# A change to a kernel

A Trainium2 kernel in raw Bass. Each change is traced through the code before it is run; then its result is given, and at the end why.

## The inputs

From the reference program:

~~~python
kernel_name = 'mk_gps_d2_gnn_r8_1b6e70'
~~~

The reference program's inputs, by name, type and shape:

~~~text
x: float32 [2500, 256]
src: int32 [42500]
dst: int32 [42500]
edge_type_8: int32 [42500]
L0_gnn_basis: float32 [4, 256, 256]
L0_gnn_comp: float32 [8, 4]
L0_gnn_loop_weight: float32 [256, 256]
L0_gnn_bias_param: float32 [256]
L0_mix_Wqkv: float32 [768, 256]
L0_mix_bqkv: float32 [768]
L0_mix_Wproj: float32 [256, 256]
L0_mix_bproj: float32 [256]
L0_mix_temperature: float32 [1, 8, 1, 1]
L0_ffn_gate_w: float32 [256, 8]
L0_ffn_gate_b: float32 [8]
L0_ffn_W1: float32 [8, 256, 512]
L0_ffn_b1: float32 [8, 512]
L0_ffn_W2: float32 [8, 512, 256]
L0_ffn_b2: float32 [8, 256]
L1_gnn_W: float32 [8, 256, 64]
L1_gnn_a: float32 [8, 128]
L1_gnn_Wo: float32 [512, 256]
L1_gnn_bo: float32 [256]
L1_mix_Wq: float32 [256, 256]
L1_mix_Wkv: float32 [512, 256]
L1_mix_Wproj: float32 [256, 256]
L1_mix_bproj: float32 [256]
L1_ffn_Wr: float32 [256, 8]
L1_ffn_br: float32 [8]
L1_ffn_W1: float32 [8, 256, 256]
L1_ffn_b1: float32 [8, 256]
L1_ffn_g1: float32 [8, 256]
L1_ffn_be1: float32 [8, 256]
L1_ffn_m1: float32 [8, 256]
L1_ffn_v1: float32 [8, 256]
L1_ffn_W2: float32 [8, 256, 256]
L1_ffn_b2: float32 [8, 256]
L1_ffn_g2: float32 [8, 256]
L1_ffn_be2: float32 [8, 256]
L1_ffn_m2: float32 [8, 256]
L1_ffn_v2: float32 [8, 256]
L1_ffn_Wo: float32 [8, 256, 256]
L1_ffn_bo: float32 [8, 256]
~~~

## The kernel

This version passes the check below. Parts that the changes do not touch are left out, as marked.

~~~python
from contextlib import ExitStack, contextmanager
import concourse.bass as bass
from concourse import mybir
F32 = mybir.dt.float32
F16 = mybir.dt.float16
I32 = mybir.dt.int32
ALU = mybir.AluOpType
ACT = mybir.ActivationFunctionType
AX = mybir.AxisListType.X
ds = bass.ds
P = 128
N = 2500
T = -(-N // P)
NP = T * P
LAST = N - (T - 1) * P
D = 256
K = D // P
E = 42500
EP, EC = 125, 340
# ... lines 20 to 22 left out
CB = EC // T
PC = 10
PW = PC + PC % 2
SC = CB - PC
H = 8
DH = D // H
SUP = 2
UN = 6
BATCH = 4
NBATCH = -(-((E + T * (P - 1)) // P) // BATCH)
# ... lines 33 to 40 left out
WIDTH = [(SUP if NARROW_AT.index(s) % 2 else 1) if s in NARROW_AT else BATCH for s in range(NBATCH)]
CLASS_AT = {BATCH: 0, SUP: QUADS, 1: QUADS + PAIRED}
FIRST_COLUMN = [(CLASS_AT[w] + WIDTH[:s].count(w)) * BATCH for s, w in enumerate(WIDTH)]
# ... lines 44 to 54 left out
        self.eng, self.sem, self.base, self.k = eng, sem, 0, 0
    def inc(self, ins):
        ins.then_inc(self.sem, 1)
        self.k += 1
# ... lines 59 to 74 left out
def tensors(nc, ctx):
    def sb(name, shape, dt=F32):
        return ctx.enter_context(nc.sbuf_tensor(name, shape, dt))
    def ps(name, shape, dt=F32):
        return ctx.enter_context(nc.psum_tensor(name, shape, dt))
    sems = []
    def sem(name):
        sems.append(nc.alloc_semaphore(name))
        return sems[-1]
# ... lines 84 to 88 left out
def layernorm_stats(dve, link, st, stats, mean, var, taken=False):
# ... lines 90 to 99 left out
    link(dve.scalar_tensor_tensor(out=s[:, :, 3], in0=s[:, :, 0], scalar=0.25, in1=s[:, :, 0], op0=ALU.mult, op1=ALU.mult))
    link(dve.tensor_tensor(var[:, :], var[:, :], s[:, :, 3], ALU.add))
XR = 4
MARK = 49152.0
SPREAD = 32 + T
# ... lines 105 to 107 left out
TILES_AT = 5
SQ_AT = 12
PUTS = 4
# ... lines 111 to 113 left out
        sb, ps, sem = tensors(nc, ctx)
# ... lines 115 to 135 left out
        before = sb("before", [P, P], F16)
# ... lines 137 to 156 left out
        spread = sb("spread", [SPREAD, T, EP], F16)
# ... lines 158 to 168 left out
        mean = sb("mean", [P, T])
        sd = sb("sd", [P, T])
        rstd = sb("rstd", [P, T])
        xn = sb("xn", [P, 3, D])
        xT = sb("xT", [P, XR, D])
# ... lines 174 to 181 left out
        p_c = ps("p_c", [P, 512])
# ... lines 183 to 187 left out
        p_h = (p_lv[:, 0], p_lv[:, 1], p_qk[:, 0], p_qk[:, 1])
        x_cleared = sem("x_cleared")
        x_in = [sem(f"x_in{g}") for g in range(NG)]
        w_in = sem("w_in")
# ... lines 192 to 195 left out
        rstd_ready = sem("rstd_ready")
        centered = sem("centered")
        xn_ready = sem("xn_ready")
        transposed = sem("transposed")
        xT_ready = sem("xT_ready")
# ... lines 201 to 239 left out
        h_ready = sem("h_ready")
        h_copied = sem("h_copied")
# ... lines 242 to 574 left out
            def deviation(lo, hi, n):
                act.wait_ge(var_ready, n)
                nc.scalar.activation(sd[:, lo:hi], sd[:, lo:hi], ACT.Sqrt).then_inc(sd_ready, 1)
# ... lines 578 to 632 left out
            def turn(t):
                pe.wait_ge(xn_ready, t + 1)
                if t >= 2:
                    pe.wait_ge(xT_ready, t - 1)
                for k in range(K):
                    last = pe.transpose(p_x[:, t % 2, k * P:(k + 1) * P], xn[:, t % 3, k * P:(k + 1) * P], st.ident[:, :])
                last.then_inc(transposed, 1)
# ... lines 640 to 750 left out
        sb, ps, sem = tensors(nc, ctx)
# ... lines 752 to 761 left out
        qT = sb("qT0", [P, 2, 2, 4 * P], BF16)
# ... lines 763 to 770 left out
        p_kv = ps("p_kv", [P, 512])
# ... lines 772 to 906 left out
            def key_features(n):
                dve.wait_ge(kx_ready, 2 * (n + 1))
                if n >= 3:
                    dve.wait_ge(kf_used, n - 2)
                dve.wait_ge(kn_ready, n + 1)
                pair = kx[:, n % 3].rearrange("p i t c -> p (i t) c")
                mate = p_kx[:, n % 2].rearrange("p i t c -> p (i t) c")
                b = mate.ap
                shifts = bass.AP(mate.tensor, mate.offset + 1, [b[0], [48, 4], [1, SHIFTS], [1, DH]])
                dve.tensor_tensor(kf[:, n % 3].rearrange("p i t (j e) -> p (i t) j e", e=DH),
                                  pair[:, :, 0:DH].unsqueeze(2).broadcast_to([P, 4, SHIFTS, DH]), shifts, ALU.mult).then_inc(kf_ready, 1)
                dve.tensor_tensor(pair[:, :, DH:DH + DH // 2], pair[:, :, 0:DH // 2], mate[:, :, 0:DH // 2],
                                  ALU.mult).then_inc(kf_ready, 1)
# ... lines 920 to 946 left out
            def query_features(q, c, i):
                n = CH * q + c
                dve.wait_ge(sel_ready, 12 * q + 2 + 2 * c + i + 1)
                dve.wait_ge(a_ready, 2 * q + i + 1)
                if n >= 3:
                    dve.wait_ge(y_done, n - 2)
                dve.tensor_tensor(fT[:, n % 3, i], a_sb[:, q % 2, i], p_sel[:, i], ALU.mult).then_inc(f_ready, 1)
# ... lines 954 to 1036 left out
            def take_kv(p):
                act.wait_ge(kf_used, HG * (p + 1))
                if p:
                    act.wait_ge(kvs_ready, 3 * p)
                for i in range(2):
                    r = slice(64 * i, 64 * i + DH + 1)
                    nc.scalar.copy(kvT[r, 0:FQ], p_kv[r, :]).then_inc(kvT_ready, 1)
                    nc.scalar.copy(kvT[r, FQ:], p_y[r, 0:FL]).then_inc(kvT_ready, 1)
# ... lines 1045 to 1050 left out
            def take_q(q):
                act.wait_ge(q_turned, q + 1)
                nc.scalar.copy(qT[0:3 * DH, q % 2], p_qT[0:3 * DH]).then_inc(qT_ready, 1)
# ... lines 1054 to 1205 left out
HS = HID0 // P
BT = 4
NBLK = T // BT
NCH = 2 * T
NBM = (2 * NP + NE * (P - 1)) // P
SETS = ((0, 4), (4, 8), (8, 12), (12, 16), (16, 18), (18, 20))
# ... lines 1212 to 1217 left out
        sb, ps, sem = tensors(nc, ctx)
# ... lines 1219 to 1221 left out
        mean = sb("mean_m", [P, T])
        sd = sb("sd_m", [P, T])
        rstd = sb("rstd_m", [P, T])
        xn = sb("xn_m", [P, T * D])
        xT = sb("xT_m", [P, 2, 2 * D])
        p_t = ps("p_t0", [P, 2, 512])
# ... lines 1228 to 1238 left out
        xn_ready = sem("xn_ready0")
        xn_kept = sem("xn_kept0")
        x_turned = sem("x_turned0")
        xT_ready = sem("xT_ready0")
# ... lines 1243 to 1254 left out
            def measure(t):
                dve.wait_ge(o_used, t + 1)
                link.inc(dve.bn_stats(st.stats[:, t * 6:(t + 1) * 6], st.x[:, t * D:(t + 1) * D]))
# ... lines 1258 to 1270 left out
            def invert(n):
                lo, hi = SETS[n]
                dve.wait_ge(sd_ready, n + 1)
                link(dve.reciprocal(rstd[:, lo:hi], sd[:, lo:hi]))
            def norm(t):
                dve.tensor_scalar(xn[:, t * D:(t + 1) * D], st.x[:, t * D:(t + 1) * D], mean[:, t:t + 1], rstd[:, t:t + 1],
                                  ALU.subtract, ALU.mult).then_inc(xn_ready, 1)
# ... lines 1278 to 1314 left out
            def deviation(n):
                lo, hi = SETS[n]
                act.wait_ge(var_ready, n + 1)
                nc.scalar.activation(sd[:, lo:hi], sd[:, lo:hi], ACT.Sqrt).then_inc(sd_ready, 1)
            def take_x(q):
                act.wait_ge(x_turned, q + 1)
                if q > 1:
                    act.wait_ge(gated, 2 * (q - 1))
                nc.scalar.copy(xT[:, q % 2], p_x[:, q % 2]).then_inc(xT_ready, 1)
# ... lines 1324 to 1346 left out
            def turn(t):
                pe.wait_ge(a_ready, t + 1)
                if t >= 2:
                    pe.wait_ge(aT_ready, t - 1)
                for k in range(K):
                    last = pe.transpose(p_t[:, t % 2, k * P:(k + 1) * P], a[:, t % 3, k * P:(k + 1) * P], st.ident[:, :])
                last.then_inc(transposed, 1)
# ... lines 1354 to 1395 left out
        sb, ps, sem = tensors(nc, ctx)
# ... lines 1397 to 1405 left out
        ones = sb("ones_m", [P, P])
# ... lines 1407 to 1423 left out
        hi = sb("hi_m", [P, NCH], F16)
        lo = sb("lo_m", [P, NCH], F16)
        lo_hot = sb("lo_hot_m", [P, NCH // CP, P, CP], F16)
        hi_val = sb("hi_val_m", [P, NCH // CP, NBM, CP], F16)
        after = sb("after_m", [1, NBM, NE])
# ... lines 1429 to 1549 left out
HF = H * HID1
def moe0(nc, io, st):
    RX = 6
    RY = 4
    with ExitStack() as ctx:
        sb, ps, sem = tensors(nc, ctx)
        xg = sb("xg", [P, RX, D])
        xT = sb("xT_g", [P, 2, D])
# ... lines 1558 to 1563 left out
        p_h = ps("p_hg", [P, 2, 512])
# ... lines 1565 to 1567 left out
        xT_ready = sem("xT_ready_g")
        h_ready = sem("h_ready_g")
# ... lines 1570 to 1627 left out
        def _(act):
            def take_x(k):
                act.wait_ge(x_turned, k + 1)
                if k > 1:
                    act.wait_ge(h_ready, k - 1)
                nc.scalar.copy(xT[:, k % 2], p_x[:, k % 2, 0:D]).then_inc(xT_ready, 1)
            def gelu(k):
# ... lines 1635 to 1638 left out
                for s in range(HS):
                    last = nc.scalar.activation(hT[:, k % 2, s * P:(s + 1) * P], p_h[:, k % 2, s * P:(s + 1) * P], ACT.Gelu,
                                                bias=st.b1_all[:, ds(e * HS + s, 1)])
# ... lines 1642 to 1649 left out
        def _(pe):
# ... lines 1651 to 1657 left out
            def first(k):
# ... lines 1659 to 1666 left out
                last.then_inc(h_ready, 1)
# ... lines 1668 to 1685 left out
ROW1 = HF + H
# ... lines 1687 to 1696 stand in the diff
        stats = sb("stats1", [P, T * 6])
# ... lines 1698 to 1716 stand in the diff
        ones = sb("ones1", [2 * H, P])
        span = sb("span1", [P, H])
        widest = sb("widest1", [P, 1])
# ... lines 1720 to 1730 stand in the diff
        came_back = [sem(f"came_back{r}") for r in range(RB)]
        x_added = sem("x_added1")
        xn_ready = sem("xn_ready1")
        transposed = sem("transposed1")
# ... lines 1735 to 1748 stand in the diff
        diag_ready = sem("diag_ready1")
        spread = sem("spread1")
# ... lines 1751 to 1753 left out
        place_stored = sem("place_stored1")
# ... lines 1755 to 1762 stand in the diff
                sp.dma_start(st.d_table[c * P:c * P + n, :], place[0:n, c]).then_inc(place_stored, 16)
            for t in range(T):
                sp.wait_ge(h_copied, t + 1)
                sp.wait_ge(s_taken, t + 1)
                sp.dma_start(st.g_table[t * P:(t + 1) * P, :], row[:, t % 2]).then_inc(row_stored[t % 2], 16)
            for u in range(2):
                sp.wait_ge(row_stored[u], 16 * (T // 2))
            sp.wait_ge(place_stored, 48)
        @block.gpsimd
        def _(pool):
            def clear(t):
                pool.memset(st.acc[:, t * ROW1:(t + 1) * ROW1], 0.0).then_inc(acc_cleared, 1)
            for t in range(T):
                if t >= RB:
                    pool.wait_ge(x_added, t - RB + 1)
                for n in range(2):
                    at = n * T + t
                    pool.indirect_dma_start(back[:, t % RB, n], None, st.y_table,
                                            bass.IndirectOffsetOnAxis(ap=st.pair_slot[:, at:at + 1], axis=0)).then_inc(came_back[t % RB], 16)
# ... lines 1782 to 1785 left out
        def _(dve):
            link = Link(dve, dv)
            def add_back(t):
                x = st.x[:, t * D:(t + 1) * D]
                dve.wait_ge(came_back[t % RB], 32 * (t // RB + 1))
                link(dve.scalar_tensor_tensor(out=x, in0=back[:, t % RB, 0], scalar=st.weight[:, 0, t:t + 1], in1=x, op0=ALU.mult, op1=ALU.add))
                link(dve.scalar_tensor_tensor(out=x, in0=back[:, t % RB, 1], scalar=st.weight[:, 1, t:t + 1], in1=x, op0=ALU.mult, op1=ALU.add))
                dve.sem_inc(x_added, 1)
                link.inc(dve.bn_stats(stats[:, t * 6:(t + 1) * 6], x))
            def measure(lo, hi):
                s = stats[:, lo * 6:hi * 6].rearrange("p (t c) -> p t c", c=6)
                m, v = mean[:, lo:hi], sd[:, lo:hi]
                dve.wait_ge(dv, link.base + link.k)
                link.inc(dve.tensor_tensor(m, s[:, :, 1], s[:, :, 4], ALU.add))
                link.inc(dve.tensor_tensor(s[:, :, 0], s[:, :, 1], s[:, :, 4], ALU.subtract))
                link(dve.tensor_tensor(v, s[:, :, 2], s[:, :, 5], ALU.add))
                link.inc(dve.tensor_scalar(m, m, 0.5, None, ALU.mult))
                link.inc(dve.tensor_scalar(v, v, 1.0 / D, LN_EPS, ALU.mult, ALU.add))
                link(dve.scalar_tensor_tensor(out=s[:, :, 3], in0=s[:, :, 0], scalar=0.25, in1=s[:, :, 0], op0=ALU.mult, op1=ALU.mult))
                link(dve.tensor_tensor(v, v, s[:, :, 3], ALU.add))
                dve.sem_inc(var_ready, 1)
            def invert(n):
# ... lines 1808 to 1879 stand in the diff
            link(dve.tensor_reduce(widest[:, :], span[:, :], AX, ALU.max))
# ... lines 1881 to 1884 left out
        def _(act):
            act.wait_ge(place_turned, 1)
            for c in range(3):
                n = min(P, NSLOT - c * P)
                last = nc.scalar.copy(place[0:n, c], p_c[0:n, 0, c * P:(c + 1) * P])
            last.then_inc(place_ready, 1)
            def deviation(n):
# ... lines 1892 to 1968 stand in the diff
    NS = 3
    HALF = ROW1 // 2
    NC = 2 * H
    EX = BATCH * NC
# ... lines 1973 to 1978 stand in the diff
        sb, ps, sem = tensors(nc, ctx)
# ... lines 1980 to 1983 left out
        where = sb("where_g", [P, NR, BATCH, P], BF16)
        ohT = sb("ohT_g", [P, NR, BATCH, P], BF16)
        parts = sb("parts_g", [P, T, 3, NC], BF16)
        node = sb("node_g", [P, NR, BATCH, 3, NC], BF16)
        n_sb = sb("n_g", [P, 2, BATCH, NC])
        score = sb("score_g", [P, 2, BATCH, H])
        z = sb("z_g", [P, T, H])
        rows_z = sb("rows_z", [P, RZ, H])
# ... lines 1992 to 1999 stand in the diff
        z_stored = sem("z_stored")
# ... lines 2001 to 2010 left out
        where_in = [sem(f"where_in{r}") for r in range(NR)]
# ... lines 2012 to 2019 left out
        msg_ready = sem("msg_ready")
# ... lines 2021 to 2026 stand in the diff
            def gather(s):
                r = s % RING
                if s >= RING:
                    pool.wait_ge(agg_done, UNIT[s - RING + 1])
                for j in range(BATCH):
                    at = FIRST_COLUMN[s] + j
                    pool.indirect_dma_start(rows[:, r, j], None, st.g_table,
                                            bass.IndirectOffsetOnAxis(ap=st.row_src[:, at:at + 1], axis=0)).then_inc(gathered[r], 16)
# ... lines 2035 to 2065 left out
        def _(dve):
# ... lines 2067 to 2097 left out
            def turned_hot(s):
# ... lines 2099 to 2101 left out
                dve.tensor_scalar(ohT[:, s % NR], where[:, s % NR], st.iota_p[:, 0:1], None, ALU.is_equal).then_inc(ohT_ready, 1)
            def tile_of(k):
                return dve.value_load(st.tile_of[0:1, k:k + 1], min_val=0, max_val=T - 1)
            def add_sum(k, tile):
# ... lines 2106 to 2109 left out
                dve.tensor_tensor(out, out, p_a[:, k % NS, :, 0:HALF], ALU.add).then_inc(agg_added, 1)
            def scores(s):
# ... lines 2112 to 2114 left out
                x = score[:, s % 2]
                if s >= 2:
                    dve.wait_ge(ex_ready, s - 1)
                link(dve.tensor_tensor(x, rows[:, s % RING, :, HF:], n[:, :, 0:H], ALU.add))
                link(dve.scalar_tensor_tensor(out=x, in0=x, scalar=LEAK, in1=x, op0=ALU.mult, op1=ALU.max))
                dve.tensor_tensor(x, x, n[:, :, H:], ALU.subtract).then_inc(score_ready, 1)
# ... lines 2121 to 2134 stand in the diff
            dve.tensor_tensor(parts[:, :, 2], s3, parts[:, :, 1], ALU.subtract).then_inc(split, 1)
            for s in range(NR):
# ... lines 2137 to 2139 left out
            for s in range(NBATCH):
                if s + 1 < NBATCH:
# ... lines 2142 to 2145 left out
                if s + NR < NBATCH:
                    turned_hot(s + NR)
                if s == NBATCH - NR:
                    context_blocks()
                weigh(s)
                now = max(0, UNIT[s] - 1, UNIT[s + 1] - 3)
                after = max(now, UNIT[s + 1] - 2, UNIT[s]) if s + 1 < NBATCH else NUNIT
                tiles = [tile_of(UNIT_COLUMN[k]) for k in range(added, after)]
# ... lines 2154 to 2159 stand in the diff
            assert added == NUNIT
        @block.scalar
        def _(act):
            def one_hot(s):
                for j in range(BATCH):
                    at = FIRST_COLUMN[s] + j
                    last = nc.scalar.activation(away[:, s % 2, j], st.iota[:, :], ACT.Abs, bias=st.dloc[:, at:at + 1], scale=-1.0)
                last.then_inc(away_ready, 1)
                if s >= RING:
                    act.wait_ge(agg_done, UNIT[s - RING + 1])
                act.wait_ge(away_ready, s + 1)
                nc.scalar.activation(oh[:, s % RING], away[:, s % 2], ACT.Relu, bias=one[:, 0:1], scale=-1.0).then_inc(oh_ready, 1)
            def nodes(s):
                if s >= NR:
                    act.wait_ge(n_ready, s - NR + 1)
                for g in range(BATCH // WIDTH[s]):
                    at = FIRST_COLUMN[s] + g * WIDTH[s]
# ... lines 2177 to 2179 left out
            def take_n(s):
# ... lines 2181 to 2183 left out
                nc.scalar.copy(n_sb[:, s % 2], p_n[:, 0:EX].rearrange("p (j c) -> p j c", j=BATCH)).then_inc(n_taken, 1)
            def exponents(s):
                act.wait_ge(score_ready, s + 1)
# ... lines 2187 to 2194 stand in the diff
            nc.scalar.activation(one[:, :], st.iota_p[:, 0:1], ACT.Identity, bias=1.0, scale=0.0)
            wide = act.value_load(st.wide_flag[0:1, 0:1], min_val=0, max_val=1)
# ... lines 2197 to 2211 left out
            for s in range(NBATCH):
                if s + 2 < NBATCH:
                    take_n(s + 2)
                if s + 1 < NBATCH:
                    exponents(s + 1)
                if s + 4 < NBATCH:
# ... lines 2218 to 2223 stand in the diff
            with pe.If(wide > 0):
                pe.sem_inc(z_done, 3)
# ... lines 2226 to 2232 left out
            def spread(s, j):
# ... lines 2234 to 2238 left out
                for k in range(3):
                    last = pe.matmul(p_n[:, j * NC:(j + 1) * NC], ohT[:, s % NR, j], node[:, s % NR, j // WIDTH[s], k],
# ... lines 2241 to 2246 stand in the diff
            for s in range(NBATCH):
                r = s % RING
                pe.wait_ge(oh_ready, s + 1)
                pe.wait_ge(msg_ready, s + 1)
                for j in range(BATCH):
                    w = WIDTH[s]
                    k = UNIT[s] + j // w
                    if j % w == 0 and k >= NS:
                        pe.wait_ge(agg_added, k - NS + 1)
                    for h in range(2):
                        last = pe.matmul(p_a[:, k % NS, h, 0:HALF], oh[:, r, j], rows[:, r, j, h * HALF:(h + 1) * HALF],
                                         start=j % w == 0, stop=j % w == w - 1)
                    if j % w == w - 1:
# ... lines 2260 to 2265 stand in the diff
        w_o, w_p, b_o, b_p = st.w_o1, st.w_p1, st.b_o1, st.b_p1
        den = sb("den", [P, T, H])
        on = sb("on", [P, 2, HF])
        onT = sb("onT", [P, 2, HF])
        d_m = sb("d_m", [P, 2, H])
        at = sb("at", [P, 2, D])
# ... lines 2272 to 2274 left out
        p_t = ps("p_to", [P, 2, 512])
# ... lines 2276 to 2278 left out
        w_in = st.w_in1
# ... lines 2280 to 2307 left out
        def _(pool):
            def bias(t):
# ... lines 2310 to 2324 left out
        def _(dve):
# ... lines 2326 to 2364 left out
            def measure(t):
                dve.wait_ge(summed, t + 1)
                link.inc(dve.bn_stats(st.stats[:, t * 6:(t + 1) * 6], st.x[:, t * D:(t + 1) * D]))
# ... lines 2368 to 2450 left out
def ffn1(nc, io, st):
    with ExitStack() as ctx:
        sb, ps, sem = tensors(nc, ctx)
        par = st.par
        mean = sb("mean_f", [P, T])
        sd = sb("sd_f", [P, T])
        rstd = sb("rstd_f", [P, T])
        xn = sb("xn_f", [P, 2, D])
# ... lines 2459 to 2473 left out
        xn_ready = sem("xn_ready_f")
        turned = sem("turned_f")
        xT_ready = sem("xT_ready_f")
# ... lines 2477 to 2522 left out
            def norm(t):
                if t >= 2:
                    dve.wait_ge(turned, t - 1)
                dve.tensor_scalar(xn[:, t % 2], st.x[:, t * D:(t + 1) * D], mean[:, t:t + 1], rstd[:, t:t + 1],
                                  ALU.subtract, ALU.mult).then_inc(xn_ready, 1)
# ... lines 2528 to 2599 left out
        def _(act):
# ... lines 2601 to 2605 left out
            def take_x(t):
                act.wait_ge(turned, t + 1)
                src = p_y[:, t // 2, 2 * (t % 2)] if t < BT else p_2[:, 0, 0:D]
                nc.scalar.copy(st.xnT[:, :, t * P:(t + 1) * P], src.rearrange("p (k n) -> p k n", k=K)).then_inc(xT_ready, 1)
# ... lines 2610 to 2622 left out
            def relu2(n):
                if n > 1:
                    act.wait_ge(y_ready, sum_of(n - 2) + 1)
                for s in range(K):
                    c = (n % NE) * K + s
                    act.wait_ge(p2_ready, K * n + s + 1)
                    nc.scalar.activation(h2[:, n % 2, s, 0:cols(n)], p_2[:, s, 0:cols(n)], ACT.Relu, bias=par["b2"][:, c:c + 1],
                                         scale=par["g2"][:, c:c + 1]).then_inc(h2_ready, 1)
# ... lines 2631 to 2649 left out
        def _(pe):
            def turn(t):
                out = p_y[:, t // 2, 2 * (t % 2)] if t < BT else p_2[:, 0, 0:D]
                pe.wait_ge(xn_ready, t + 1)
                for k in range(K):
                    last = pe.transpose(out[:, k * P:(k + 1) * P], xn[:, t % 2, k * P:(k + 1) * P], st.ident[:, :])
                last.then_inc(turned, 1)
# ... lines 2657 to 2671 left out
            def first(n):
                e, at = n % NE, (n // NE) * BT * P
# ... lines 2674 to 2704 left out
            def bias(n):
# ... lines 2706 to 2709 left out
                for j in range(BT):
                    r, at = rows(n, j), ((n // NE) * BT + j) * P
# ... lines 2712 to 2748 left out
def program(nc, io):
    with ExitStack() as ctx:
        st = Store()
        def sb(name, shape, dt=F32):
            return ctx.enter_context(nc.sbuf_tensor(name, shape, dt))
        st.x = sb("x", [P, T * D])
        st.ident = sb("ident", [P, P])
        st.iota = sb("iota", [P, P])
        st.w_g0 = sb("w_g0", [P, K, 8])
        st.b_g0 = sb("b_g0", [P, 8])
        st.logit = sb("logit", [P, T, NE])
        st.xn_table = nc.dram_tensor("xn_table", (NP, D), F32).ap()
        st.w_in0 = ctx.enter_context(nc.semaphore("w_in0"))
        st.w_g0_in = ctx.enter_context(nc.semaphore("w_g0_in"))
        st.rowmask = sb("rowmask", [P, 1])
        st.stats = sb("x_stats", [P, T * 6])
        st.row_rel = sb("row_rel", [P, NSLOT], I32)
        st.row_src = sb("row_src", [P, NSLOT + PAD], I32)
        st.dloc = sb("dloc", [P, NSLOT + PAD])
        st.tile_of = sb("tile_of", [1, NSLOT + PAD], I32)
        st.h_table = nc.dram_tensor("h_table", (NP, R * D), F32).ap()
        st.h_rows = st.h_table.rearrange("n (r d) -> (n r) d", r=R)
# ... lines 2771 to 2796 left out
        st.moe_w_in = ctx.enter_context(nc.semaphore("moe_w_in"))
        st.y_table = nc.dram_tensor("y_table", (NBM * P, D), F32).ap()
        st.weight = sb("pair_weight", [P, 2, T])
        st.pair_slot = sb("pair_slot", [P, NCH], I32)
        st.w_h1 = sb("w_h1", [P, K, HF])
        st.w_a1 = sb("w_a1", [P, K, 2 * H])
        with ExitStack() as moe:
            st.w1 = moe.enter_context(nc.sbuf_tensor("w1", [P, NE * K * HID0], F32))
            st.w2 = moe.enter_context(nc.sbuf_tensor("w2", [P, NE * HS * D], F32))
            st.b1_all = moe.enter_context(nc.sbuf_tensor("b1_all", [P, NE * HS], F32))
# ... lines 2807 to 2811 left out
        st.g_table = nc.dram_tensor("g_table", (NP, ROW1), F32).ap()
        st.d_table = nc.dram_tensor("d_table", (NSLOT, P), mybir.dt.bfloat16).ap()
        st.z_table = nc.dram_tensor("z_table", (NP, H), F32).ap()
        with ExitStack() as gat:
            st.s_all = gat.enter_context(nc.sbuf_tensor("s_all", [P, T * 2 * H], F32))
# ... lines 2817 to 2819 left out
            st.context = gat.enter_context(nc.sbuf_tensor("context", [P, 2, P + 1], F32))
# ... lines 2821 to 2823 left out
            st.qT = gat.enter_context(nc.sbuf_tensor("qT", [P, T * D], F32))
            st.xnT = st.qT[:, :].rearrange("p (k n) -> p k n", k=K)
            st.iota_p = gat.enter_context(nc.sbuf_tensor("iota_p", [P, 1], F32))
            st.acc = gat.enter_context(nc.sbuf_tensor("acc", [P, T * ROW1], F32))
            st.w_o1 = gat.enter_context(nc.sbuf_tensor("w_o1", [P, HF // P, D], F32))
            st.w_p1 = gat.enter_context(nc.sbuf_tensor("w_p1", [P, K, D], F32))
# ... lines 2830 to 2835 stand in the diff
                return gat.enter_context(nc.sbuf_tensor(name, shape, F32))
            st.ffn_w_in = [gat.enter_context(nc.semaphore(f"ffn_w_in{e}")) for e in range(NE)]
            st.par_in = gat.enter_context(nc.semaphore("par_in"))
# ... lines 2839 to 2864 left out
    io, fed = {}, {}
# ... lines 2866 to 2868 left out
        io[name] = nc.dram_tensor(f"in_{name}", a.shape, _mybir.dt.from_np(a.dtype), kind="ExternalInput").ap()
# ... lines 2870 to 2873 left out
~~~

## The check

Each version is built for the chip and then run in the instruction-level simulator with its race detector on. The run must end, and the outputs must be finite and agree with the reference within bounds. A version can fail by a data race, a semaphore race, a deadlock, NaN or inf, wrong values, a read of memory that it has not written, or a refusal by the build. The simulator fills memory that was never written with NaN and refuses most reads of bytes that still belong to an earlier tile.

## Change 1, to the kernel above

~~~diff
--- before.py
+++ after.py
@@ -1687,10 +1687,8 @@
 LEAK = 0.2
 S_RANGE = 40.0
 RB = 4
-GROUPS = ((0, 1), (1, 2), (2, 4), (4, 6), (6, 9), (9, 13), (13, 20))
-ADDED = ((2, 3), (4,), (5,), (6, 7), (8,), (9, 10), (11,), (12,), (13, 14), (15, 16), (17, 18), (19,)) + ((),) * 8
-FIRST = {lo: n for n, (lo, _) in enumerate(GROUPS) if n >= 2}
-assert GROUPS[-1][1] == T
+XN = 4
+GROUPS = ((0, 1), (1, 2)) + tuple((t, t + 2) for t in range(2, T - 2, 2)) + ((T - 2, T - 1), (T - 1, T))
 def front1(nc, io, st):
     with ExitStack() as ctx:
         sb, ps, sem = tensors(nc, ctx)
@@ -1698,19 +1696,12 @@
         mean = sb("mean1", [P, T])
         sd = sb("sd1", [P, T])
         rstd = sb("rstd1", [P, T])
-        xn = sb("xn1", [P, 2, D])
-        xT = sb("xT1", [P, 2, D])
+        lift = sb("lift1", [P, T])
+        xn = sb("xn1", [P, XN, D])
         w_h = st.w_h1
         w_a = st.w_a1
         back = sb("back1", [P, RB, 2, D])
-        w_kv = sb("w_kv1", [P, K, 2 * D])
-        w_q = sb("w_q1", [P, K, D])
-        live = sb("live1", [P, T])
         row = sb("row1", [P, 2, ROW1])
-        neg = sb("neg1", [P, 2, 2 * D])
-        k_f = sb("k_f1", [P, 2, D])
-        v_m = sb("v_m1", [P, 2, 2, P + 1])
-        context = st.context
         ends = sb("ends1", [P, 2 * H])
         end = sb("end1", [2 * H, 1])
         diag = sb("diag1", [2 * H, 2 * H])
@@ -1720,11 +1711,9 @@
         place = sb("place1", [P, 3, P], mybir.dt.bfloat16)
         diag_p = sb("diag_p1", [P, P])
         p_t = ps("p_t1", [P, 2, 512])
-        p_h = ps("p_h1", [P, 512])
-        p_kv = ps("p_kv1", [P, 2, 512])
+        p_h = ps("p_h1", [P, 2, 512])
         p_q = ps("p_q1", [P, 512])
         p_c = ps("p_c1", [P, 2, 512])
-        w_in = sem("w_in1")
         dv = sem("dv_front1")
         var_ready = sem("var_ready1")
         sd_ready = sem("sd_ready1")
@@ -1735,14 +1724,9 @@
         xT_ready = sem("xT_ready1")
         h_ready = sem("h_ready1")
         h_copied = sem("h_copied1")
-        kv_ready = sem("kv_ready1")
-        kv_used = sem("kv_used1")
+        rstd_ready = sem("rstd_ready1")
         q_ready = sem("q_ready1")
-        q_used = sem("q_used1")
         s_taken = sem("s_taken1")
-        neg_ready = sem("neg_ready1")
-        exp_ready = sem("exp_ready1")
-        c_ready = sem("c_ready1")
         row_stored = [sem(f"row_stored{u}") for u in range(2)]
         ends_ready = sem("ends_ready1")
         ends_turned = sem("ends_turned1")
@@ -1755,8 +1739,8 @@
         block = ctx.enter_context(nc.Block())
         @block.sync
         def _(sp):
-            sp.dma_start(w_kv[:, :, :], io["wkv1"].rearrange("(k p) o -> p k o", p=P)).then_inc(w_in, 16)
-            sp.dma_start(w_q[:, :, :], io["wq1"].rearrange("(k p) o -> p k o", p=P)).then_inc(w_in, 16)
+            sp.dma_start(st.w_kv1[:, :, :], io["wkv1"].rearrange("(k p) o -> p k o", p=P)).then_inc(st.w_kv_in, 16)
+            sp.dma_start(st.w_q1[:, :, :], io["wq1"].rearrange("(k p) o -> p k o", p=P)).then_inc(st.w_kv_in, 16)
             sp.wait_ge(place_ready, 1)
             for c in range(3):
                 n = min(P, NSLOT - c * P)
@@ -1808,72 +1792,40 @@
                 lo, hi = GROUPS[n]
                 dve.wait_ge(sd_ready, n + 1)
                 link(dve.reciprocal(rstd[:, lo:hi], sd[:, lo:hi]))
-            def norm(t):
+                dve.scalar_tensor_tensor(out=lift[:, lo:hi], in0=mean[:, lo:hi], scalar=-1.0, in1=rstd[:, lo:hi],
+                                         op0=ALU.mult, op1=ALU.mult).then_inc(rstd_ready, 1)
+            def take(t):
+                dve.wait_ge(q_ready, t + 1)
                 if t >= 2:
-                    dve.wait_ge(transposed, t - 1)
-                dve.tensor_scalar(xn[:, t % 2], st.x[:, t * D:(t + 1) * D], mean[:, t:t + 1], rstd[:, t:t + 1],
-                                  ALU.subtract, ALU.mult).then_inc(xn_ready, 1)
-            def take(t):
-                u = t % 2
-                dve.wait_ge(kv_ready, t + 1)
-                if t:
-                    dve.wait_ge(exp_ready, t)
-                if t >= 2:
-                    dve.wait_ge(c_ready, t - 1)
-                dve.tensor_scalar(neg[:, u, 0:D], p_kv[:, u, 0:D], 0.0, None, ALU.min)
-                link.inc(dve.tensor_scalar(v_m[:, u, :, 0:P], p_kv[:, u, D:].rearrange("p (c e) -> p c e", c=2), live[:, t:t + 1], None, ALU.mult))
-                link.inc(dve.tensor_copy(v_m[:, u, :, P:P + 1], live[:, t:t + 1].unsqueeze(1).broadcast_to([P, 2, 1])))
-                dve.wait_ge(q_ready, t + 1)
-                dve.tensor_scalar(neg[:, u, D:], p_q[:, 0:D], 0.0, None, ALU.min).then_inc(neg_ready, 1)
-                if t >= 2:
-                    dve.wait_ge(row_stored[u], 16 * (t // 2))
-                dve.tensor_copy(row[:, u, HF:], p_q[:, D:D + H])
-                dve.tensor_copy(st.s_all[:, t * 2 * H:(t + 1) * 2 * H], p_q[:, D:D + 2 * H]).then_inc(s_taken, 1)
-            def features(t):
-                u = t % 2
-                dve.wait_ge(exp_ready, t + 1)
-                dve.scalar_tensor_tensor(out=k_f[:, u], in0=p_kv[:, u, 0:D], scalar=0.0, in1=neg[:, u, 0:D],
-                                         op0=ALU.max, op1=ALU.add).then_inc(kv_used, 1)
-                dve.scalar_tensor_tensor(out=st.qT[:, t * D:(t + 1) * D], in0=p_q[:, 0:D], scalar=0.0, in1=neg[:, u, D:],
-                                         op0=ALU.max, op1=ALU.add).then_inc(q_used, 1)
+                    dve.wait_ge(row_stored[t % 2], 16 * (t // 2))
+                at = t % XN * 2 * H
+                dve.tensor_copy(row[:, t % 2, HF:], p_q[:, at:at + H])
+                dve.tensor_copy(st.s_all[:, t * 2 * H:(t + 1) * 2 * H], p_q[:, at:at + 2 * H]).then_inc(s_taken, 1)
             link(dve.tensor_tensor(diag_p[:, :], st.ident[:, :], st.iota[:, :], ALU.mult))
             link(dve.tensor_reduce(st.iota_p[:, :], diag_p[:, :], AX, ALU.add))
-            link(dve.memset(live[:, :], 1.0))
-            link(dve.tensor_copy(live[:, T - 1:T], st.rowmask[:, :]))
             link(dve.memset(st.cb[:, :, :], 0.0))
             link(dve.memset(ones[:, :], 1.0))
-            for n in range(2):
-                add_back(n)
-                measure(*GROUPS[n])
+            for n, (lo, hi) in enumerate(GROUPS):
+                for t in range(lo, hi):
+                    add_back(t)
+                measure(lo, hi)
+                if n:
+                    for t in range(*GROUPS[n - 1]):
+                        take(t)
                 invert(n)
-                norm(n)
-            for t in range(T):
-                take(t)
-                for u in ADDED[t][0:1]:
-                    add_back(u)
-                features(t)
-                for u in ADDED[t][1:]:
-                    add_back(u)
-                starting = FIRST.get(t + 2)
-                if starting is not None:
-                    measure(*GROUPS[starting])
-                    invert(starting)
-                if t + 2 < T:
-                    norm(t + 2)
+            take(T - 1)
             dve.wait_ge(s_taken, T)
             s3 = st.s_all[:, :].rearrange("p (t c) -> p c t", t=T)[:, 0:H, :]
             link.inc(dve.tensor_reduce(ends[:, 0:H], s3, AX, ALU.max))
             link(dve.tensor_reduce(span[:, :], s3, AX, ALU.min))
             link(dve.tensor_scalar(ends[:, H:], span[:, :], -1.0, None, ALU.mult))
             dve.sem_inc(ends_ready, 1)
-            dve.wait_ge(c_ready, T)
-            link(dve.tensor_copy(context[:, :, :], p_c[:, :, 0:P + 1]))
             dve.wait_ge(ends_turned, 1)
-            link(dve.tensor_reduce(end[:, :], p_q[0:2 * H, 0:P], AX, ALU.max))
+            link(dve.tensor_reduce(end[:, :], p_c[0:2 * H, 1, 0:P], AX, ALU.max))
             link(dve.tensor_scalar(diag[:, :], st.ident[0:2 * H, 0:2 * H], end[:, 0:1], None, ALU.mult))
             dve.sem_inc(diag_ready, 1)
             dve.wait_ge(spread, 1)
-            link(dve.tensor_copy(ends[:, :], p_kv[:, 0, 0:2 * H]))
+            link(dve.tensor_copy(ends[:, :], p_c[:, 1, P:P + 2 * H]))
             link.inc(dve.tensor_copy(st.s_max[:, :], ends[:, 0:H]))
             link(dve.tensor_tensor(span[:, :], ends[:, 0:H], ends[:, H:], ALU.add))
             link(dve.tensor_scalar(st.s_unit[:, :], span[:, :], 1.0 / S_RANGE, 1.0, ALU.mult, ALU.max))
@@ -1892,77 +1844,67 @@
                 lo, hi = GROUPS[n]
                 act.wait_ge(var_ready, n + 1)
                 nc.scalar.activation(sd[:, lo:hi], sd[:, lo:hi], ACT.Sqrt).then_inc(sd_ready, 1)
+            def norm(t):
+                if t >= XN:
+                    act.wait_ge(transposed, t - XN + 1)
+                nc.scalar.activation(xn[:, t % XN], st.x[:, t * D:(t + 1) * D], ACT.Identity, bias=lift[:, t:t + 1],
+                                     scale=rstd[:, t:t + 1]).then_inc(xn_ready, 1)
             def take_x(t):
                 act.wait_ge(transposed, t + 1)
-                if t >= 2:
-                    act.wait_ge(h_ready, t - 1)
-                nc.scalar.copy(xT[:, t % 2], p_t[:, t % 2, 0:D]).then_inc(xT_ready, 1)
-            deviation(0)
-            take_x(0)
-            deviation(1)
-            for t in range(T):
-                if t + 1 < T:
-                    take_x(t + 1)
-                act.wait_ge(neg_ready, t + 1)
-                nc.scalar.activation(neg[:, t % 2], neg[:, t % 2], ACT.Exp).then_inc(exp_ready, 1)
-                starting = FIRST.get(t + 2)
-                if starting is not None:
-                    deviation(starting)
+                nc.scalar.copy(st.qT[:, t * D:(t + 1) * D], p_t[:, t % 2, 0:D]).then_inc(xT_ready, 1)
+            def take_h(t):
                 act.wait_ge(h_ready, t + 1)
                 if t >= 2:
                     act.wait_ge(row_stored[t % 2], 16 * (t // 2))
-                nc.scalar.copy(row[:, t % 2, 0:HF], p_h[:, :]).then_inc(h_copied, 1)
+                nc.scalar.copy(row[:, t % 2, 0:HF], p_h[:, t % 2]).then_inc(h_copied, 1)
+            for n, (lo, hi) in enumerate(GROUPS):
+                deviation(n)
+                act.wait_ge(rstd_ready, n + 1)
+                for t in range(lo, hi):
+                    norm(t)
+                for t in range(lo, hi):
+                    take_x(t)
+                if n:
+                    for t in range(*GROUPS[n - 1]):
+                        take_h(t)
+            take_h(T - 1)
         @block.tensor
         def _(pe):
             for c in range(3):
                 n = min(P, NSLOT - c * P)
                 last = pe.transpose(p_c[0:n, 0, c * P:(c + 1) * P], st.dloc[:, c * P:c * P + n], st.ident[:, :])
             last.then_inc(place_turned, 1)
-            pe.wait_ge(w_in, 32)
             pe.wait_ge(place_ready, 1)
             def turn(t):
                 pe.wait_ge(xn_ready, t + 1)
                 if t >= 2:
                     pe.wait_ge(xT_ready, t - 1)
                 for k in range(K):
-                    last = pe.transpose(p_t[:, t % 2, k * P:(k + 1) * P], xn[:, t % 2, k * P:(k + 1) * P], st.ident[:, :])
+                    last = pe.transpose(p_t[:, t % 2, k * P:(k + 1) * P], xn[:, t % XN, k * P:(k + 1) * P], st.ident[:, :])
                 last.then_inc(transposed, 1)
-            def context_product(t):
-                pe.wait_ge(kv_used, t + 1)
-                for c in range(2):
-                    last = pe.matmul(p_c[:, c, 0:P + 1], k_f[:, t % 2, c * P:(c + 1) * P], v_m[:, t % 2, c], start=t == 0, stop=t == T - 1)
-                last.then_inc(c_ready, 1)
             turn(0)
-            for t in range(T):
-                pe.wait_ge(xT_ready, t + 1)
-                halves = [xT[:, t % 2, k * P:(k + 1) * P] for k in range(K)]
-                if t >= 2:
-                    pe.wait_ge(kv_used, t - 1)
-                for k in range(K):
-                    last = pe.matmul(p_kv[:, t % 2], halves[k], w_kv[:, k], start=k == 0, stop=k == K - 1)
-                last.then_inc(kv_ready, 1)
-                if t:
-                    pe.wait_ge(q_used, t)
-                for c in range(2):
+            for n, (lo, hi) in enumerate(GROUPS):
+                for t in range(lo, hi):
+                    pe.wait_ge(xT_ready, t + 1)
+                    halves = [st.qT[:, t * D + k * P:t * D + (k + 1) * P] for k in range(K)]
+                    if t >= XN:
+                        pe.wait_ge(s_taken, t - XN + 1)
+                    at = t % XN * 2 * H
                     for k in range(K):
-                        pe.matmul(p_q[:, c * P:(c + 1) * P], w_q[:, k, c * P:(c + 1) * P], halves[k], start=k == 0, stop=k == K - 1)
-                for k in range(K):
-                    last = pe.matmul(p_q[:, D:D + 2 * H], halves[k], w_a[:, k], start=k == 0, stop=k == K - 1)
-                last.then_inc(q_ready, 1)
-                if t + 1 < T:
-                    turn(t + 1)
-                if t:
-                    context_product(t - 1)
-                if t:
-                    pe.wait_ge(h_copied, t)
-                for k in range(K):
-                    last = pe.matmul(p_h[:, :], halves[k], w_h[:, k], start=k == 0, stop=k == K - 1)
-                last.then_inc(h_ready, 1)
-            context_product(T - 1)
+                        last = pe.matmul(p_q[:, at:at + 2 * H], halves[k], w_a[:, k], start=k == 0, stop=k == K - 1)
+                    last.then_inc(q_ready, 1)
+                    if t + 1 == hi and hi < T:
+                        for u in range(*GROUPS[n + 1]):
+                            turn(u)
+                    if t >= 2:
+                        pe.wait_ge(h_copied, t - 1)
+                    for k in range(K):
+                        last = pe.matmul(p_h[:, t % 2], halves[k], w_h[:, k], start=k == 0, stop=k == K - 1)
+                    last.then_inc(h_ready, 1)
             pe.wait_ge(ends_ready, 1)
-            pe.transpose(p_q[0:2 * H, 0:P], ends[:, :], st.ident[:, :]).then_inc(ends_turned, 1)
+            pe.transpose(p_c[0:2 * H, 1, 0:P], ends[:, :], st.ident[:, :]).then_inc(ends_turned, 1)
             pe.wait_ge(diag_ready, 1)
-            pe.matmul(p_kv[:, 0, 0:2 * H], ones[:, :], diag[:, :], start=True, stop=True).then_inc(spread, 1)
+            pe.matmul(p_c[:, 1, P:P + 2 * H], ones[:, :], diag[:, :], start=True, stop=True).then_inc(spread, 1)
 def attend(nc, io, st):
     RING = 6
     NR = 4
@@ -1973,6 +1915,10 @@
     UNIT = [sum(BATCH // w for w in WIDTH[:s]) for s in range(NBATCH + 1)]
     UNIT_COLUMN = [FIRST_COLUMN[s] + j for s in range(NBATCH) for j in range(0, BATCH, WIDTH[s])]
     NUNIT = UNIT[NBATCH]
+    SPAN = 8
+    KV_AT, CONTEXT_AT, Q_AT = (0, 3), (4, 7), (5, 6)
+    TAKE_KV, TAKE_Q = (2, 5), SPAN
+    assert T // 2 * SPAN + 2 < NBATCH - NR
     RZ = 3
     BF16 = mybir.dt.bfloat16
     with ExitStack() as ctx:
@@ -1992,8 +1938,14 @@
         idx_z = sb("idx_z", [P, RZ], I32)
         oh_z = sb("oh_z", [P, 2, P])
         zsum = sb("zsum", [P, T * H])
+        low = sb("low_g", [P, 2 * D])
+        k_f = sb("k_f_g", [P, 2, D])
+        v_m = sb("v_m_g", [P, 2, 2, P + 1])
         p_n = ps("p_n", [P, 512])
-        p_e = ps("p_e", [P, 512])
+        p_e = p_n[:, EX:EX + BATCH * H]
+        p_c = p_n[:, P:P + 2 * (P + 1)].rearrange("p (c n) -> p c n", c=2)
+        p_w = ps("p_w", [P, 512])
+        p_kv, p_q = p_w, p_w
         p_a = ps("p_ag", [P, NS, 2, 512])
         p_z = p_a[:, 0]
         z_ready = sem("z_ready")
@@ -2021,6 +1973,17 @@
         agg_done = sem("agg_done_g")
         agg_added = sem("agg_added_g")
         gathered = [sem(f"gathered_g{r}") for r in range(RING)]
+        kv_done = sem("kv_done_g")
+        k_low = sem("k_low_g")
+        k_exp = sem("k_exp_g")
+        v_taken = sem("v_taken_g")
+        k_made = sem("k_made_g")
+        c_done = sem("c_done_g")
+        q_done = sem("q_done_g")
+        q_low = sem("q_low_g")
+        q_exp = sem("q_exp_g")
+        q_made = sem("q_made_g")
+        q_pairs = st.qT[:, :].rearrange("p (m t c n) -> p m c t n", t=2, c=2, n=P)
         block = ctx.enter_context(nc.Block())
         @block.gpsimd
         def _(pool):
@@ -2121,14 +2084,34 @@
             def weigh(s):
                 dve.wait_ge(ex_ready, s + 1)
                 feats = rows[:, s % RING, :, 0:HF].rearrange("p j (h o) -> p j h o", h=H)
-                ex = p_e[:, 0:BATCH * H].rearrange("p (j h) -> p j h", j=BATCH)
+                ex = p_e.rearrange("p (j h) -> p j h", j=BATCH)
                 dve.tensor_tensor(feats, feats, ex.unsqueeze(3).broadcast_to([P, BATCH, H, HID1]), ALU.mult).then_inc(msg_ready, 1)
+            def key_features(t):
+                dve.wait_ge(k_exp, t + 1)
+                if t >= 2:
+                    dve.wait_ge(c_done, t - 1)
+                dve.scalar_tensor_tensor(out=k_f[:, t % 2], in0=p_kv[:, 0:D], scalar=0.0, in1=low[:, 0:D],
+                                         op0=ALU.max, op1=ALU.add).then_inc(k_made, 1)
+            def query_features(m):
+                dve.wait_ge(q_exp, m + 1)
+                dve.scalar_tensor_tensor(out=st.qT[:, m * 2 * D:(m + 1) * 2 * D], in0=p_q[:, :], scalar=0.0, in1=low[:, :],
+                                         op0=ALU.max, op1=ALU.add).then_inc(q_made, 1)
+            def behind(s):
+                m, phase = divmod(s - 1, SPAN)
+                if m < T // 2 and phase in TAKE_KV:
+                    key_features(2 * m + TAKE_KV.index(phase))
+                m, phase = divmod(s - 1 - TAKE_Q, SPAN)
+                if 0 <= m < T // 2 and phase == 0:
+                    query_features(m)
             def context_blocks():
+                dve.wait_ge(c_done, T)
+                link(dve.tensor_copy(st.context[:, :, :], p_c))
                 for g in range(4):
                     r = slice(g * DH, (g + 1) * DH)
                     for c in range(2):
                         dve.tensor_copy(st.cb[r, c, g * DH:(g + 1) * DH], st.context[r, c, g * DH:(g + 1) * DH])
                         dve.tensor_copy(st.cb[r, c, P + g:P + g + 1], st.context[r, c, P:P + 1])
+            link(dve.memset(v_m[:, :, :, P:], 1.0))
             link(dve.tensor_copy(parts[:, :, 0], s3))
             link(dve.tensor_tensor(s3, s3, parts[:, :, 0], ALU.subtract))
             link(dve.tensor_copy(parts[:, :, 1], s3))
@@ -2154,6 +2137,7 @@
                 while added < now:
                     add_sum(added, tiles.pop(0))
                     added += 1
+                behind(s)
             for tile in tiles:
                 add_sum(added, tile)
                 added += 1
@@ -2187,8 +2171,38 @@
                 if s:
                     act.wait_ge(msg_ready, s)
                 nc.scalar.activation(rows[:, s % RING, :, HF:], score[:, s % 2], ACT.Exp)
-                nc.scalar.activation(p_e[:, 0:BATCH * H].rearrange("p (j h) -> p j h", j=BATCH), score[:, s % 2],
+                nc.scalar.activation(p_e.rearrange("p (j h) -> p j h", j=BATCH), score[:, s % 2],
                                      ACT.Exp).then_inc(ex_ready, 1)
+            def take_kv(t):
+                act.wait_ge(kv_done, t + 1)
+                if t >= 2:
+                    act.wait_ge(c_done, t - 1)
+                if t:
+                    act.wait_ge(k_made, t)
+                if t >= 2 and t % 2 == 0:
+                    act.wait_ge(q_made, t // 2 - 1)
+                nc.scalar.activation(low[:, 0:D], p_kv[:, 0:D], ACT.Relu, scale=-1.0).then_inc(k_low, 1)
+                v = p_kv[:, D:].rearrange("p (c e) -> p c e", c=2)
+                if t == T - 1:
+                    nc.scalar.copy(v_m[:, t % 2, :, P:], st.rowmask[:, 0:1].unsqueeze(1).broadcast_to([P, 2, 1]))
+                    nc.scalar.activation(v_m[:, t % 2, :, 0:P], v, ACT.Copy, scale=st.rowmask[:, 0:1]).then_inc(v_taken, 1)
+                else:
+                    nc.scalar.copy(v_m[:, t % 2, :, 0:P], v).then_inc(v_taken, 1)
+                act.wait_ge(k_low, t + 1)
+                nc.scalar.activation(low[:, 0:D], low[:, 0:D], ACT.Exp, scale=-1.0).then_inc(k_exp, 1)
+            def take_q(m):
+                act.wait_ge(q_done, m + 1)
+                act.wait_ge(k_made, 2 * m + 2)
+                nc.scalar.activation(low[:, :], p_q[:, :], ACT.Relu, scale=-1.0).then_inc(q_low, 1)
+                act.wait_ge(q_low, m + 1)
+                nc.scalar.activation(low[:, :], low[:, :], ACT.Exp, scale=-1.0).then_inc(q_exp, 1)
+            def behind(s):
+                m, phase = divmod(s, SPAN)
+                if m < T // 2 and phase in TAKE_KV:
+                    take_kv(2 * m + TAKE_KV.index(phase))
+                m, phase = divmod(s - TAKE_Q, SPAN)
+                if 0 <= m < T // 2 and phase == 0:
+                    take_q(m)
             s3 = st.s_all[:, :].rearrange("p (t c) -> p t c", t=T)
             for h in range(H):
                 nc.scalar.activation(z[:, :, h], s3[:, :, h], ACT.Exp, bias=st.z_bias[:, h:h + 1], scale=st.z_scale[:, h:h + 1]).then_inc(z_ready, 1)
@@ -2218,6 +2232,7 @@
                     one_hot(s + 4)
                 if s + NR < NBATCH:
                     nodes(s + NR)
+                behind(s)
         @block.tensor
         def _(pe):
             wide = pe.value_load(st.wide_flag[0:1, 0:1], min_val=0, max_val=1)
@@ -2241,6 +2256,44 @@
                                      start=k == 0, stop=k == 2)
                 if j == BATCH - 1:
                     last.then_inc(n_ready, 1)
+            def kv_half(t, k):
+                if k == 0 and t:
+                    pe.wait_ge(k_made, t)
+                    pe.wait_ge(v_taken, t)
+                if k == 0 and t == 0:
+                    pe.wait_ge(st.w_kv_in, 32)
+                if k == 0 and t >= 2 and t % 2 == 0:
+                    pe.wait_ge(q_made, t // 2)
+                at = t * D + k * P
+                last = pe.matmul(p_kv[:, :], st.qT[:, at:at + P], st.w_kv1[:, k], start=k == 0, stop=k == K - 1)
+                if k == K - 1:
+                    last.then_inc(kv_done, 1)
+            def q_part(m, c, k):
+                if c == 0 and k == 0:
+                    pe.wait_ge(k_made, 2 * m + 2)
+                    pe.wait_ge(v_taken, 2 * m + 2)
+                last = pe.matmul(p_q[:, :].rearrange("p (t c n) -> p c t n", t=2, c=2)[:, c], st.w_q1[:, k, c * P:(c + 1) * P], q_pairs[:, m, k],
+                                 start=k == 0, stop=k == K - 1)
+                if c == 1 and k == K - 1:
+                    last.then_inc(q_done, 1)
+            def context_half(t, c):
+                if c == 0:
+                    pe.wait_ge(k_made, t + 1)
+                    pe.wait_ge(v_taken, t + 1)
+                last = pe.matmul(p_c[:, c], k_f[:, t % 2, c * P:(c + 1) * P], v_m[:, t % 2, c], start=t == 0, stop=t == T - 1,
+                                 skip_group_check=True)
+                if c == 1:
+                    last.then_inc(c_done, 1)
+            def between(s, j):
+                m, phase = divmod(s, SPAN)
+                if m >= T // 2 or j % 2 == 0:
+                    return
+                if phase in KV_AT:
+                    kv_half(2 * m + KV_AT.index(phase), j // 2)
+                if phase in CONTEXT_AT:
+                    context_half(2 * m + CONTEXT_AT.index(phase), j // 2)
+                if phase in Q_AT:
+                    q_part(m, Q_AT.index(phase), j // 2)
             for s in range(3):
                 for j in range(BATCH):
                     spread(s, j)
@@ -2260,6 +2313,7 @@
                         last.then_inc(agg_done, 1)
                     if s + 3 < NBATCH:
                         spread(s + 3, j)
+                    between(s, j)
 def out1(nc, io, st):
     with ExitStack() as ctx:
         sb, ps, sem = tensors(nc, ctx)
@@ -2830,6 +2884,9 @@
             st.b_o1 = gat.enter_context(nc.sbuf_tensor("b_o1", [P, D], F32))
             st.b_p1 = gat.enter_context(nc.sbuf_tensor("b_p1", [P, D], F32))
             st.w_in1 = gat.enter_context(nc.semaphore("w_in_o1"))
+            st.w_kv1 = gat.enter_context(nc.sbuf_tensor("w_kv1", [P, K, 2 * D], F32))
+            st.w_q1 = gat.enter_context(nc.sbuf_tensor("w_q1", [P, K, D], F32))
+            st.w_kv_in = gat.enter_context(nc.semaphore("w_kv_in"))
             front1(nc, io, st)
             attend(nc, io, st)
             def gat_sb(name, shape):
~~~

### Trace

1. Inventory, in diff order.
 - front1: drops the k/v/q work, `neg`, `k_f`, `v_m`, `w_in`. Adds `lift`, `xn` of 4 slots, `p_h` of 2 banks, and `rstd_ready`. `p_q` becomes four 16-column slots.
 - front1 sync: weights load into `st.w_kv1` and `st.w_q1` on `st.w_kv_in`.
 - front1 DVE and ACT: norm moves to ACT, x transposed lands in `st.qT`, and `take` is reordered.
 - front1 PE: group order changes, and the end of the routine uses `p_c[:, 1]`.
 - attend constants: `SPAN`, `KV_AT`, `CONTEXT_AT`, `Q_AT`.
 - attend buffers: `low`, `k_f`, `v_m`, `p_w`. `p_e` and `p_c` become views of `p_n`.
 - attend semaphores and `q_pairs`: ten new counters.
 - attend DVE, ACT, PE: `key_features`, `take_kv`, `kv_half`, `context_half`, `q_part` run inside the batch loop.
 - program: `w_kv1`, `w_q1`, `w_kv_in` are allocated in `gat`.

2. Does front1 stall at its new groups? GROUPS is (0,1), (1,2), (2,4) ... (16,18), (18,19), (19,20). PE does `turn(0)`, then q of tile 0, then `turn(1)`, h of 0, q of 1, `turn(2)`, `turn(3)`, h of 1. ACT at n=2 does norm 2, 3, take_x 2, 3, then `take_h(1)`. DVE at n=2 does `take(1)`, needing `q_ready` 2, before `invert(2)`; PE increments that before it asks for xn 2. h of 3 waits `h_copied` 2, given by `take_h(1)` on ACT at n=2. `take(4)` needs `row_stored[0]` at 32, so `h_copied` 3, which ACT gives at the end of n=3; DVE takes tile 4 at n=4. At the end `take(19)` and `take_h(19)` follow the loops. These trips finish.

3. Who writes `lift` and `rstd` before ACT reads them? `link(dve.reciprocal(...))` precedes the `lift` instruction, whose increment of `rstd_ready` ACT waits for at n+1. `xn` slots reuse after `transposed >= t - 3`. Identity with bias and scale computes rstd·x − mean·rstd, the same normalisation. Values agree here.

4. `p_q` in front1: could two engines meet in its bank? PE writes slot t % 4 with only `s_taken >= t - 3`, while DVE reads an earlier slot through `p_q[:, at:at + H]`. Bytes are disjoint. For t=3, PE may write columns 48 to 63 while DVE reads columns 32 to 47 of tile 2. The Trainium skill's PSUM page states that two engines on one bank and quadrant collide even at disjoint columns. Whether the two instants overlap depends on timing. This remains a possible conflict.

5. `p_w` in attend: 512 floats, one bank. `kv_half(t)` for t=1 waits `k_made` 1 and `v_taken` 1; t=2 adds `q_made` 1. `q_part(0)` waits `k_made` 2 and `v_taken` 2. ACT reads behind `kv_done`, and DVE reads behind `k_exp`. `low` is rewritten only after `k_made` or `q_made`. The q groups for c=0 and c=1 run one after the other, so the second start harms no open sum. `query_features(m)` overwrites `qT` after `q_done`, when its reads are over. This bank is closed.

6. Do the waits between PE and DVE cycle? E + 20·127 = 45040, 352 columns, so NBATCH = 88, and 82 < 84 holds. PE at s=8, j=1 waits for `q_made` 1, which DVE issues at the end of s=9. With width 4 DVE there needs `agg_done` only up to batch 7 and scores fed by spreads of PE iteration 7, so it proceeds. With a width-1 batch at 8 or 9, `now` could demand a unit that PE has not reached. `NARROW_AT` is left out, so no cycle can be established.

7. Layout of `p_n`. EX = 4·16 = 64, so `p_n` proper is columns 0 to 63. `p_e` is 64 to 95. `p_c` is 128 to 385. All lie in the 512 columns of one 2 KiB bank, on 128 partitions. Bytes do not overlap. ACT now writes `p_e` in `exponents(s + 1)` while PE may issue `spread(s + 3, j)` into the same bank; this is the same kind of possible conflict as in step 4.

8. Does the context sum survive the sharing? `context_half` has `start=t == 0, stop=t == T - 1`, so one sum per c stays open over 20 tiles. `spread` has `start=k == 0` into `p_n[:, j * NC:(j + 1) * NC]`. First trips: m=0, phase 4, s=4. At j=1 `context_half(0, 0)` starts c=0, and at j=3 `context_half(0, 1)` starts c=1. At s=5, `spread(8, 0)` starts a group in columns 0 to 15.

9. The skill's PSUM page says a matmul with the first flag clears written-bits over the whole 2 KiB bank on the written quadrants, and that a later matmul without it overwrites where the bit is clear. The spread output has all 128 partitions, so all four quadrants' bits are cleared, columns 128 to 385 included. The data stays but is no longer added to.

10. Next trip: s=7, j=1, `context_half(1, 0)` with t=1, start false. Since s=4, spreads of batches 8, 9 and part of 10 have started groups, with `spread(10, 1)` issued right before it in PE order. Its bits are clear, so tile 1 overwrites tile 0. Middle trip: t=10, m=5, s=44, again after `spread(47, 1)`. Last: t=19, m=9, s=79, j=1 and 3; `s + 3 = 82 < 88`, so spreads still precede it. Hence `p_c` ends holding tile 19's product alone.

11. Could another line save it? `skip_group_check=True` only skips a check by its name; it changes no flag or bit. `context_blocks` waits `c_done` 20 and copies `p_c` to `st.context` directly, adding nothing. No earlier partial is evacuated. The result is finite, because `p_c` was written and `v_m` is filled in both slots (the ones memset, then ACT copies).

12. Remaining operands: TensorE reads `qT`, weights and `k_f` from SBUF; DVE takes one PSUM input in `key_features`. `w_kv_in` counts 32 for two DMAs, and PE waits 32. Legal.

13. Weighing. The certain fault, on every schedule, is the lost context sum of steps 8 to 11: 19 of 20 tiles vanish from both numerator and denominator, so the attention result departs widely from the reference while remaining finite. Same-bank meetings (steps 4 and 7) are possible and depend on timing; a stall depends on an unseen list. The forecast is wrong values.

Verdict before the run: it gives wrong values (chance of passing: 12 in 100).

### Result

The version failed with a data race.

~~~text
PsumBankConflict: PSUM bank conflict (core 0): DVE READ(p_q1) and the earlier PE WRITE(p_q1) both use PSUM bank 4, partitions 0-31, and nothing orders them: the earlier instruction is PE instruction #3014 and engine DVE is only synchronized with PE instructions through #3010.
Prior Instruction I-18946 :  PE Matmult out=[dt.float32@p_q1_set+48:[[512, 128], [1, 16]]] in=[dt.float32@w_a1_set+16:[[32, 128], [1, 16]], dt.float32@qT_set+896:[[5120, 128], [1, 128]]] start_tensor_calc=False stop_tensor_calc=True tile_size=(128, 128) tile_position=(0, 0)  update:S[q_ready1]++1
Current Instruction I-18403 : DVE TensorCopy wait:S[row_stored0]>=16 out=[dt.float32@row1_set+512:[[1040, 128], [1, 8]]] in=[dt.float32@p_q1_set+32:[[512, 128], [1, 8]]] 
~~~

## Trying a fix

Step 4 found this. The Matmult at `p_q1_set+48` is PE #3014; the TensorCopy reads `p_q1_set+32`, and DVE is synchronized only through #3010, both in bank 4. Steps 7 to 10 name the same slip in `p_n`; separate banks mend both, and step 6's cycle needs care.

~~~diff
--- before.py
+++ after.py
@@ -1713,5 +1713,5 @@
         p_t = ps("p_t1", [P, 2, 512])
         p_h = ps("p_h1", [P, 2, 512])
-        p_q = ps("p_q1", [P, 512])
+        p_q = ps("p_q1", [P, 2, 512])
         p_c = ps("p_c1", [P, 2, 512])
         dv = sem("dv_front1")
@@ -1799,7 +1799,6 @@
                 if t >= 2:
                     dve.wait_ge(row_stored[t % 2], 16 * (t // 2))
-                at = t % XN * 2 * H
-                dve.tensor_copy(row[:, t % 2, HF:], p_q[:, at:at + H])
-                dve.tensor_copy(st.s_all[:, t * 2 * H:(t + 1) * 2 * H], p_q[:, at:at + 2 * H]).then_inc(s_taken, 1)
+                dve.tensor_copy(row[:, t % 2, HF:], p_q[:, t % 2, 0:H])
+                dve.tensor_copy(st.s_all[:, t * 2 * H:(t + 1) * 2 * H], p_q[:, t % 2, 0:2 * H]).then_inc(s_taken, 1)
             link(dve.tensor_tensor(diag_p[:, :], st.ident[:, :], st.iota[:, :], ALU.mult))
             link(dve.tensor_reduce(st.iota_p[:, :], diag_p[:, :], AX, ALU.add))
@@ -1888,9 +1887,8 @@
                     pe.wait_ge(xT_ready, t + 1)
                     halves = [st.qT[:, t * D + k * P:t * D + (k + 1) * P] for k in range(K)]
-                    if t >= XN:
-                        pe.wait_ge(s_taken, t - XN + 1)
-                    at = t % XN * 2 * H
+                    if t >= 2:
+                        pe.wait_ge(s_taken, t - 1)
                     for k in range(K):
-                        last = pe.matmul(p_q[:, at:at + 2 * H], halves[k], w_a[:, k], start=k == 0, stop=k == K - 1)
+                        last = pe.matmul(p_q[:, t % 2, 0:2 * H], halves[k], w_a[:, k], start=k == 0, stop=k == K - 1)
                     last.then_inc(q_ready, 1)
                     if t + 1 == hi and hi < T:
@@ -1909,5 +1907,5 @@
     RING = 6
     NR = 4
-    NS = 3
+    NS = 2
     HALF = ROW1 // 2
     NC = 2 * H
@@ -1943,6 +1941,6 @@
         v_m = sb("v_m_g", [P, 2, 2, P + 1])
         p_n = ps("p_n", [P, 512])
-        p_e = p_n[:, EX:EX + BATCH * H]
-        p_c = p_n[:, P:P + 2 * (P + 1)].rearrange("p (c n) -> p c n", c=2)
+        p_e = ps("p_e", [P, 512])[:, 0:BATCH * H]
+        p_c = ps("p_cg", [P, 512])[:, 0:2 * (P + 1)].rearrange("p (c n) -> p c n", c=2)
         p_w = ps("p_w", [P, 512])
         p_kv, p_q = p_w, p_w
@@ -2113,4 +2111,5 @@
                         dve.tensor_copy(st.cb[r, c, P + g:P + g + 1], st.context[r, c, P:P + 1])
             link(dve.memset(v_m[:, :, :, P:], 1.0))
+            link(dve.memset(p_c, 0.0))
             link(dve.tensor_copy(parts[:, :, 0], s3))
             link(dve.tensor_tensor(s3, s3, parts[:, :, 0], ALU.subtract))
@@ -2132,11 +2131,11 @@
                     context_blocks()
                 weigh(s)
-                now = max(0, UNIT[s] - 1, UNIT[s + 1] - 3)
+                now = max(0, UNIT[s + 1] - NS)
                 after = max(now, UNIT[s + 1] - 2, UNIT[s]) if s + 1 < NBATCH else NUNIT
                 tiles = [tile_of(UNIT_COLUMN[k]) for k in range(added, after)]
+                behind(s)
                 while added < now:
                     add_sum(added, tiles.pop(0))
                     added += 1
-                behind(s)
             for tile in tiles:
                 add_sum(added, tile)
@@ -2281,5 +2280,5 @@
                     pe.wait_ge(k_made, t + 1)
                     pe.wait_ge(v_taken, t + 1)
-                last = pe.matmul(p_c[:, c], k_f[:, t % 2, c * P:(c + 1) * P], v_m[:, t % 2, c], start=t == 0, stop=t == T - 1,
+                last = pe.matmul(p_c[:, c], k_f[:, t % 2, c * P:(c + 1) * P], v_m[:, t % 2, c], start=False, stop=t == T - 1,
                                  skip_group_check=True)
                 if c == 1:
~~~

Each `p_q` bank is rewritten only after its `take`, which already precedes the next `invert`. Both routines need exactly eight banks. In `attend`, `p_e` and `p_c` own banks; a zeroed `p_c` with no start flag keeps both halves' sums. `NS = 2` tightens `agg_added`, so `now` covers each batch, and `behind` runs before those adds so PE never waits on its own later units. Left-out lines using `NS`, or the simulator's view of sums without a start, remain risks. Chance of passing: 71 in 100.

The patched version passed the check.

The run confirms the patched version as a whole; it was not run on a chip. The patch cures the fault, giving up two of four `p_q` slots and one of three `p_a` slots, so PE has less room ahead of DVE. No run tested the `attend` hunks alone. "the same slip" is false of steps 8 to 10: they concern written-bits. "separate banks mend both" is false too: the two halves still share one bank, which the patch meets with the zeroing of `p_c` and `start=False`.

## Why change 1 failed

The deciding rule, in the message and the Trainium skill's PSUM page alike, is bank and 32-partition quadrant, not bytes. The original kernel also had one bank, but `pe.wait_ge(q_used, t)` held PE until DVE had finished with it. A chip is exposed too: where the accesses overlap, that page gives error 1004 and wrong reads even at disjoint columns.

The trace in hindsight. Step 4 found the very pair, tiles 2 and 3, then closed with "This remains a possible conflict." Step 13 repeated "depend on timing". It was assumed that a bank conflict needs actual overlap. The check has a race detector, which asks for order, and for this pair there was none: the `t >= XN` guard skips the `s_taken` wait for tile 3's matmul, and the chain through `rstd_ready` starts at `invert(2)`, which comes before `take(2)`. front1 also runs before attend, so this fault is met first.

No run tested steps 8 to 11. By the rule in step 9, the spreads would clear the context sum's bits. The patched version gives `p_c` its own bank.

Step 8 missed a smaller fault: `context_half(0, 1)` itself starts in the same bank and, by that page, clears the bits of c=0, so tile 1 would overwrite tile 0's c=0 product. The patched version zeroes `p_c` and starts neither half, so each sum holds whether its bits are set or clear. No run tested step 7's meeting of `p_e` with PE either; the patched version gives `p_e` its own bank and runs DVE's `behind(s)` before the adds.

To carry over. When a change packs several tiles' matmul outputs into one PSUM bank to loosen a wait, check for each pair of engines that their accesses to one bank and quadrant are ordered, not just that the columns differ. Rank an unordered pair as a failure of a race-detecting check, and rank faults that stop the run by which routine runs first.
